# A change to a kernel

A Trainium2 kernel in Tile. Each change is traced through the code before it is run; then its result is given, and at the end why.

## The inputs

The reference program's inputs, by name, type and shape:

~~~text
x: float32 [8, 100, 1024]
ctx_2048: float32 [8, 722, 1024]
L0_attn_Wq: float32 [1024, 1024]
L0_attn_Wk: float32 [1024, 1024]
L0_attn_Wv: float32 [1024, 2048]
L0_attn_Wg: float32 [1024, 2048]
L0_attn_Wo: float32 [2048, 1024]
L0_attn_g_norm_weight: float32 [256]
L0_xattn_wq: float32 [1024, 2048]
L0_xattn_wk: float32 [1024, 512]
L0_xattn_wv: float32 [1024, 512]
L0_xattn_wo: float32 [2048, 1024]
L0_xattn_wk_ctx: float32 [1024, 512]
L0_xattn_wv_ctx: float32 [1024, 512]
L0_xattn_q_norm_w: float32 [128]
L0_xattn_k_norm_w: float32 [128]
L0_ffn_w_gate: float32 [4096, 1024]
L0_ffn_w_up: float32 [4096, 1024]
L0_ffn_w_down: float32 [1024, 4096]
~~~

## The kernel

This version passes the check below. Parts that the changes do not touch are left out, as marked.

~~~python
import math
import concourse.bass as bass
import concourse.tile as tile
from concourse import bass_isa, mybir
from concourse.masks import make_identity
from concourse._compat import with_exitstack
F32 = mybir.dt.float32
FR = mybir.dt.float32r
AF = mybir.ActivationFunctionType
ALU = mybir.AluOpType
PSUM = bass.MemoryType.PSUM
DRAM = bass.MemoryType.DRAM
RED = bass_isa.ReduceOp
P = 128
B, T, D = 8, 100, 1024
NB = 4
N = NB * T
KT = D // P
QT = KT // 2
SC, SH = 722, 362
SN = [SH, SC - SH]
NC = 7
ORDER = (6, 5, 0, 1, 2, 3, 4)
# ... lines 24 to 28 left out
NKV = 4
NHID = 32
UNITS = NHID // 2
NEG = -1.0e30
WARM = 16
LN_EXP = "natural_log_exp_and_others"
@with_exitstack
def decoder_layer(ctx, tc, xT, cT, w1, wo1, w2, wo2, wc, w3, wd, gw, qw, kw, trig, dec, mask, out):
    nc = tc.nc
    def sbuf(name, bufs, side=None):
        return tc.tile_pool(name=name, bufs=bufs, side=side, reuse_waits="tile")
    cp = ctx.enter_context(sbuf("const", 1))
    wp = ctx.enter_context(sbuf("wp", 1))
    dr = ctx.enter_context(tc.tile_pool(name="dr", bufs=1, space=DRAM))
    ps = ctx.enter_context(tc.tile_pool(name="ps", bufs=1, space=PSUM))
    banks = {"a": 3, "s": 4, "v": 1}
    def bank(tag):
        return ps.tile([P, 512], F32, tag=tag, name=tag, bufs=banks[tag])
    def f32(ap):
        return ap.bitcast(F32)
    def bt(ap):
        return ap.rearrange("p (b t) -> p b t", b=NB)
    def split(dst, src):
        return split2(dst[:, 0], dst[:, 1], src)
    def split2(hi, lo, src):
        return nc.scalar.copy(hi, src), nc.vector.tensor_tensor(lo, src, f32(hi), ALU.subtract)
    def load_w(src, w=None, pinned=None):
        st = wp.tile([P, KT * P], F32, tag="wst", name="wst", bufs=3)
        if w is None:
            w = wp.tile([P, 2, KT * P], FR, tag="w", name="w", bufs=4)
        nc.sync.dma_start(out=st, in_=src)
        if pinned:
            with tc.issue_after(pinned[0].ins), tc.issue_after(pinned[1].ins):
                split(w, st)
        else:
            split(w, st)
        return w
    def load_ws(i):
        w = wp.tile([P, 2, KT * P], FR, tag="w", name="w", bufs=4)
        nc.sync.dma_start(out=f32(w), in_=f32(wcd[i]))
        return w
    pin = tc.keep_in_program_order
    def mm3(acc, lh, ll, rh, rl, start, stop, chain=False, pinned=False):
        i = nc.tensor.matmul(acc, lh, rh, start=start, stop=False, skip_group_check=chain)
        if pinned:
            pin(i)
        nc.tensor.matmul(acc, lh, rl, start=False, stop=False, skip_group_check=chain)
        nc.tensor.matmul(acc, ll, rh, start=False, stop=stop, skip_group_check=chain)
    def mmw(acc, w, k, rh, rl, start, stop, pinned=False):
        c = slice(k * P, (k + 1) * P)
        mm3(acc, w[:, 0, c], w[:, 1, c], rh, rl, start, stop, pinned=pinned)
    turn = [0]
    def acc_tag():
        turn[0] += 1
        return "as"[turn[0] % 2]
    def between(todo, k):
        if todo and k in todo:
            todo[k]()
            return True
        return False
    def proj(w, z, n=N, tag="a", todo=None):
        acc = bank(tag)[:, :n]
        for k in range(KT):
            pinned = between(todo, k)
            t = z[k // QT]
            mmw(acc, w, k, t[:, 0, k % QT, :n], t[:, 1, k % QT, :n], k == 0, k == KT - 1, pinned)
        return acc
    def ln_exp():
        tc.keep_in_program_order(nc.scalar.preload_act_table_set(LN_EXP))
    def inv_root(pool, ss, eps, n=N, pin=False, at=None):
        r = pool.tile([P, n], F32, tag="r0", name="r0") if at is None else at
        ln = nc.scalar.activation(r, ss, AF.Ln, bias=eps)
        if pin:
            tc.keep_in_program_order(ln)
        nc.scalar.activation(r, r, AF.Exp, scale=-0.5)
        q = pool.tile([P, n], F32, tag="r1", name="r1")
        nc.scalar.activation(q, r, AF.Square)
        nc.vector.scalar_tensor_tensor(q, ss, eps, q, ALU.add, ALU.mult)
        out = q if at is None else at
        nc.vector.scalar_tensor_tensor(out, q, 3.0, r, ALU.subtract, ALU.mult)
        return out
    def all_red(pool, x, tag, op=RED.add):
        y = pool.tile([P, N], F32, tag=tag, name=tag)
        nc.gpsimd.partition_all_reduce(y, x, P, op)
        return y
    def rope(pool, acc, cosw, sinw, tag="t1", op=ALU.add, swapped=None):
        t1 = pool.tile([P, N], F32, tag=tag, name=tag)
        t2 = pool.tile([P, N], F32, tag="t2", name="t2") if swapped is None else swapped
        h = P // 2
        nc.scalar.copy(t2[0:h], acc[h:P])
        nc.scalar.copy(t2[h:P], acc[0:h])
        nc.vector.tensor_tensor(bt(t1), bt(acc), cosw[:, None, :].to_broadcast([P, NB, T]), ALU.mult)
        nc.vector.tensor_tensor(bt(t2), bt(t2), sinw[:, None, :].to_broadcast([P, NB, T]), ALU.mult)
        nc.vector.tensor_tensor(t1, t1, t2, op)
        return t1
    def tokens_first(pool, acc, copied=True):
        vt = acc
        if copied:
            vt = pool.tile([P, N], F32, tag="vt", name="vt", bufs=1)
            nc.scalar.copy(vt, acc)
        tr = bank("s")
        for b in range(NB):
            nc.tensor.transpose(tr[0:T, b * P:(b + 1) * P], vt[:, b * T:(b + 1) * T], ident)
        return tr[0:T]
    o1d = dr.tile([NH1, P, 2, 2, 2, N], FR, name="o1d")
    qd = dr.tile([NKV, 4, P, B, 2, T], FR, name="qd")
    kd = dr.tile([NKV, P, B, 2, T], FR, name="kd")
    vd = dr.tile([NKV, T, B, 2, P], FR, name="vd")
    o2d = dr.tile([B, P, NKV, 4, 2, T], FR, name="o2d")
    zd = dr.tile([2, P, KT, N], F32, name="zd")
    zd2 = dr.tile([2, P, KT, N], F32, name="zd2")
    wcd = dr.tile([2 * NKV, P, 2, KT * P], FR, name="wcd")
    hd = dr.tile([QT - 1, 7, P, 2, QT, N], FR, name="hd")
    h3d = dr.tile([4, P, 2, QT, N], FR, name="h3d")
    bp = ctx.enter_context(sbuf("big", 2 * KT // QT))
    def big(shape):
        return bp.tile(shape, FR, tag="big", name="big")
    ident = cp.tile([P, P], F32, name="ident")
    make_identity(nc, ident)
    onem = cp.tile([P, P], F32, name="onem")
    nc.vector.memset(onem, 1.0 / D)
    onem7 = cp.tile([P, P], F32, name="onem7")
    nc.vector.memset(onem7, 1.0 / (D - P))
    warm = bank("v")
    for _ in range(WARM):
        nc.tensor.matmul(warm[:, 0:P], onem, onem, start=True, stop=True)
    def const(v, name):
        t = cp.tile([P, 1], F32, name=name)
        nc.vector.memset(t, v)
        return t
    eps_ln = const(1e-5, "eps_ln")
    eps_o = const(256e-5, "eps_o")
    eps_k = const(128e-6, "eps_k")
    rks = []
    for i in range(2):
        rk = cp.tile([P, 6], F32, name=f"rk{i}")
        nc.vector.memset(rk, 1.0)
        rks.append(rk)
    msk = cp.tile([P, 2, T], F32, name="msk")
    wts = cp.tile([P, 4], F32, name="wts")
    gws = cp.tile([P, 2], F32, name="gws")
    kws = cp.tile([P, 1], F32, name="kws")
    tq = cp.tile([P, 2, T], F32, name="tq")
    tk = cp.tile([P, 2, T], F32, name="tk")
    def load_constants(p, trg):
        dcy = p.tile([T, NH1, T], F32, name="dcy", bufs=1)
        nc.sync.dma_start(out=dcy, in_=dec)
        nc.sync.dma_start(out=msk, in_=mask)
        nc.sync.dma_start(out=wts[:, 0:2], in_=gw)
        nc.sync.dma_start(out=wts[:, 2:3], in_=qw)
        nc.sync.dma_start(out=wts[:, 3:4], in_=kw)
        nc.vector.tensor_scalar(gws, wts[:, 0:2], -8.0, None, ALU.mult)
        nc.vector.tensor_scalar(kws, wts[:, 3:4], -0.5 * math.sqrt(P), None, ALU.mult)
        nc.vector.tensor_scalar(tq, trg[:, 2:4], wts[:, 2:3], None, ALU.mult)
        nc.vector.tensor_scalar(tk, trg[:, 2:4], wts[:, 3:4], None, ALU.mult)
        for t in (tq, tk):
            sw = p.tile([P, T], F32, tag="vt", name="sw", bufs=1)
            nc.vector.tensor_copy(sw, t[:, 1])
            nc.vector.tensor_copy(t[0:P // 2, 1], sw[P // 2:P])
            nc.vector.tensor_copy(t[P // 2:P, 1], sw[0:P // 2])
        return dcy
    def out_proj(half, w, load_o, res, yp, ybufs, p, make_z, dst, z, todo=None):
        og = load_o(half)
        y = None
        s1 = p.tile([P, N], F32, tag="s1", name="s1", bufs=2)
        early = {}
        first = 4 if half == 0 else 1
        for ms in [range(first)] + [[m] for m in range(first, KT)]:
            accs = [bank(("aaasaaaa", "sssaaass")[half][m])[:, :N] for m in ms]
            if half == 1 and KT - 1 in ms:
                todo = {QT: lambda: early.update(norm_early(y, s1, p))}
            for c in range(2):
                for m, acc in zip(ms, accs):
                    if half == 1 and m < 3:
                        with tc.high_priority():
                            wt = load_w(w[m, c])
                    else:
                        wt = load_w(w[m, c])
                    for k in range(KT):
                        kt = c * KT + k
                        pinned = between(todo, k) if c == 0 and m == ms[0] else False
                        rh, rl = og(kt)
                        a = acc if len(rh.shape) == 2 else bt(acc)
                        mmw(a, wt, k, rh, rl, kt == 0, kt == 2 * KT - 1, pinned)
            todo = None
            if y is None:
                y = yp.tile([P, KT, N], F32, tag="y", name="y", bufs=ybufs)
            for m, acc in zip(ms, accs):
                rs = yp.tile([P, N], F32, tag="rs", name="rs", bufs=2)
                nc.sync.dma_start(out=rs, in_=res[half, :, m])
                if early:
                    nc.vector.tensor_tensor(rs, rs, early["mean"], ALU.subtract)
                    with tc.high_priority():
                        nc.vector.tensor_tensor(y[:, m], acc, rs, ALU.add)
                else:
                    nc.vector.tensor_tensor(y[:, m], acc, rs, ALU.add)
                    add_up(s1, y, m)
        def whole():
            z.append(make_z(half))
            scaled(y, norm_root(y, s1, p), lambda m: dst[half, :, m], z[half])
        def late():
            norm_late(y, early, p)
            z.append(make_z(half))
            scaled(y, inv_root(p, early["vs"], eps_ln), lambda m: dst[half, :, m], z[half])
        if half == 0:
            return {QT: whole}, y
        sq = squares(y, p, [KT - 1])
        return {QT: lambda: summed(early["delta"], y[:, KT - 1], True, True),
                KT - 1: lambda: (summed(early["var"], early["sq"], True), summed(early["var"], sq, False, True), late())}, y
    def summed(acc, x, start=False, stop=False):
        pin(nc.tensor.matmul(acc, onem, x, start=start, stop=stop, skip_group_check=True))
    def add_up(s1, y, m):
        if m > 0:
            nc.vector.tensor_tensor(s1, y[:, 0] if m == 1 else s1, y[:, m], ALU.add)
    def squares(y, p, ms):
        s2 = None
        for m in ms:
            sq = p.tile([P, y.shape[2]], F32, tag="sq", name="sq", bufs=2)
            nc.scalar.activation(sq, y[:, m], AF.Square)
            if s2 is None:
                s2 = sq
            else:
                s3 = p.tile([P, y.shape[2]], F32, tag="s2", name="s2", bufs=2)
                nc.vector.tensor_tensor(s3, s2, sq, ALU.add)
                s2 = s3
        return s2
    def scaled(y, r, dst, z=None):
        for m in range(KT):
            nc.vector.scalar_tensor_tensor(y[:, m], y[:, m], -0.5, r, ALU.mult, ALU.mult)
            if z is not None:
                split(z[m // QT][:, :, m % QT], y[:, m])
            nc.sync.dma_start(out=dst(m), in_=y[:, m])
    def norm_root(y, s1, p):
        n = y.shape[2]
        mean = bank("s")[:, :n]
        pin(nc.tensor.matmul(mean, onem, s1, start=True, stop=True))
        for m in range(KT):
            nc.vector.tensor_tensor(y[:, m], y[:, m], mean, ALU.subtract)
        var = bank("v")[:, :n]
        nc.tensor.matmul(var, onem, squares(y, p, range(KT)), start=True, stop=True)
        vs = p.tile([P, n], F32, tag="vs", name="vs")
        nc.scalar.copy(vs, var)
        return inv_root(p, vs, eps_ln, n)
    def norm_early(y, s1, p):
        first = KT - 1
        mean, delta, var = bank("s")[:, :N], bank("s")[:, :N], bank("v")[:, :N]
        pin(nc.tensor.matmul(mean, onem7, s1, start=True, stop=True))
        for m in range(first):
            nc.vector.tensor_tensor(y[:, m], y[:, m], mean, ALU.subtract)
        return {"mean": mean, "delta": delta, "var": var, "sq": squares(y, p, range(first))}
    def norm_late(y, e, p):
        def less(ms):
            for m in ms:
                pin(nc.vector.tensor_tensor(y[:, m], y[:, m], e["delta"], ALU.subtract))
        e["vs"] = p.tile([P, N], F32, tag="vs", name="vs")
        nc.scalar.activation(e["vs"], e["delta"], AF.Square)
        less(range(QT))
        pin(nc.vector.tensor_tensor(e["vs"], e["var"], e["vs"], ALU.subtract))
        less(range(QT, KT))
    H = QT * P
    def load_raw(src):
        st = wp.tile([P, KT * P], F32, tag="wst", name="wst", bufs=3)
        if isinstance(src, list):
            for i, s in enumerate(src):
                nc.sync.dma_start(out=st[:, i * H:(i + 1) * H].rearrange("p (u c) -> p u c", u=QT), in_=s)
        else:
            nc.sync.dma_start(out=st, in_=src)
        return st
    def w_split(src, w=None):
        if w is None:
            w = wp.tile([P, 2, KT * P], FR, tag="w", name="w", bufs=4)
        split(w, src)
        return w
    def seven(pool, src0, src1, zb, tags, temp=None, got=None, into=None):
        r0, r1 = load_raw(src0), load_raw(src1)
        a11, a12, a21, a22 = r0[:, :H], r0[:, H:], r1[:, :H], r1[:, H:]
        x, y, z = (bank(t)[:, :N] for t in tags)
        def prod(acc, wt, b, start=True, stop=True):
            t, c = wt
            for k in range(QT):
                e = slice(c * H + k * P, c * H + (k + 1) * P)
                mm3(acc, t[:, 0, e], t[:, 1, e], zb[b][:, 0, k], zb[b][:, 1, k],
                    start and k == 0, stop and k == QT - 1, True)
        def first(acc, name):
            with tc.high_priority():
                if into is not None:
                    nc.vector.tensor_tensor(into[name], acc, into[name], ALU.add)
                    return None
                t = temp()
                nc.scalar.copy(t, acc)
            return t
        def rest(t, acc, name):
            with tc.high_priority():
                t = t if into is None else into[name]
                nc.vector.tensor_tensor(t, acc, t, ALU.add)
            if got is not None:
                got(name, t)
        ta = w_split(r0)
        v = pool.tile([P, 2 * H], F32, tag="ws", name="ws", bufs=1)
        nc.vector.tensor_tensor(v[:, :H], a21, a22, ALU.add)
        nc.vector.tensor_tensor(a21, a11, a21, ALU.subtract)
        nc.vector.tensor_tensor(a11, v[:, :H], a11, ALU.subtract)
        nc.vector.tensor_tensor(v[:, H:], a12, a11, ALU.subtract)
        yield
        prod(x, (ta, 0), "b11")
        p1 = first(x, "c11")
        td = pool.tile([P, 2, H], FR, tag="wd", name="wd", bufs=1)
# ... lines 336 to 359 left out
    def in_turn(units):
        at = sorted((7 * i + 2 * j, i) for i in range(len(units)) for j in range(-1, 7))
        started = {}
        for _, i in at:
            make, then = units[i]
            if i not in started:
                started[i] = make()
            try:
                next(started[i])
            except StopIteration:
                then()
    with sbuf("l1", 2) as p:
        def temp():
            return p.tile([P, N], F32, tag="tp", name="tp", bufs=10)
        zb = {}
        for half in range(2):
            for j in (1, 2):
                zb["b%d%d" % (j, half + 1)] = big([P, 2, QT, N])
            if half == 0:
                st = wp.tile([P, KT * P], F32, tag="wst", name="wst", bufs=3)
                w0 = wp.tile([P, 2, KT * P], FR, tag="w", name="w", bufs=4)
# ... lines 381 to 383 left out
            for k in range(KT):
                xs = temp()
                if half == 0 and k % 2 == 0:
                    c = slice(k * P, (k + 2) * P)
                    split(w0[:, :, c], st[:, c])
                nc.sync.dma_start(out=xs, in_=xT[half, :, k])
                at = split(zb["b%d%d" % (k // QT + 1, half + 1)][:, :, k % QT], xs)
                if half == 1 and k == 5:
                    wk0 = load_w(w1[0, 1], pinned=at)
                    trg = p.tile([P, 4, T], F32, name="trg", bufs=1)
                    nc.sync.dma_start(out=trg, in_=trig)
        x = [[zb["b11"], zb["b21"]], [zb["b12"], zb["b22"]]]
        dcy = load_constants(p, trg)
        def mixed(k):
            if k == 0:
                for name in ("t1", "t2", "t3"):
                    zb[name] = p.tile([P, 2, QT, N], FR, tag="zt", name=name, bufs=3)
# ... lines 401 to 404 left out
            r["t3"] = temp()
            for name, dst, a, b in (("t3", "t3", "b22", "b12"), ("t1", "b12", "b12", "b11"),
                                    ("t2", "b22", "b22", "b12"), ("t4", "b21", "b21", "b22")):
                nc.vector.tensor_tensor(r[dst], r[a], r[b], ALU.subtract)
                if name == "t4":
                    r4.append(r[dst])
                else:
                    split(zb[name][:, :, k], r[dst])
        r4 = []
        HB = ((0, 0), (1, 1), (0, 1), (1, 0))
        qk, v, oo, ss = {}, {}, {}, {}
        def of_qk(half, i, acc):
            qk[half, i] = rope(p, acc, trg[:, 2 * i], trg[:, 2 * i + 1], f"qk{i}", ALU.subtract)
        def of_v(half, blk, acc, copied):
            tr = tokens_first(p, acc, copied)
            v[half, blk] = p.tile([T, NB * P], F32, tag=f"v{blk}", name="vv")
            nc.scalar.copy(v[half, blk], tr)
        def core(h):
            for half in range(2):
                q, k = qk[half, 0], qk[half, 1]
                pf = p.tile([T, NB, T], F32, tag="pf", name="pf")
                s = bt(bank("v")[0:T, :N])
                for b in range(NB):
                    e = slice(b * T, (b + 1) * T)
                    nc.tensor.matmul(s[:, b], k[:, e], q[:, e], start=True, stop=True)
                nc.vector.tensor_tensor(pf, s, dcy[:, h, None, :].to_broadcast([T, NB, T]), ALU.mult)
                ot = p.tile([P, 2, N], F32, tag="ot", name="ot")
                sq = p.tile([P, 2, N], F32, tag="sq", name="sq", bufs=1)
                for blk in range(2):
                    vv = v[half, blk]
                    o = bank("s")[:, :N]
                    for b in range(NB):
                        nc.tensor.matmul(bt(o)[:, b], vv[:, b * P:(b + 1) * P], pf[:, b], start=True, stop=True)
                    nc.scalar.activation(ot[:, blk], o, AF.Copy, scale=gws[:, blk:blk + 1])
                    nc.scalar.activation(sq[:, blk], o, AF.Square)
                nc.vector.tensor_tensor(sq[:, 0], sq[:, 0], sq[:, 1], ALU.add)
                oo[half], ss[half] = ot, all_red(p, sq[:, 0], "ss")
            w = wp.tile([P, 2, KT * P], FR, tag="w", name="w", bufs=4)
            st = load_raw(wc[h])
            nc.scalar.copy(w[:, 0], st)
            nc.scalar.activation(w[:, 1], f32(w[:, 0]), AF.Copy, scale=-1.0)
            nc.sync.dma_start(out=f32(wcd[h]), in_=f32(w))
            nc.gpsimd.dma_start(out=f32(wcd[h])[:, 1], in_=st, accum_op=ALU.add)
        def gated(h, g):
            ln_exp()
            rs = [inv_root(p, ss[half], eps_o, pin=True) for half in range(2)]
            for half, r in enumerate(rs):
                t = oo[half]
                nc.vector.tensor_tensor(t, t, r[:, None, :].to_broadcast([P, 2, N]), ALU.mult)
                for blk in range(2):
                    nc.vector.tensor_tensor(t[:, blk], t[:, blk], g[half, blk], ALU.mult)
                of = p.tile([P, 2, N], FR, tag="of", name="of", bufs=1)
                split2(of, t, t)
                nc.sync.dma_start(out=f32(o1d[h, :, half, :, 0]), in_=f32(of))
                nc.sync.dma_start(out=f32(o1d[h, :, half, :, 1]), in_=t)
        def silu(acc, t=None):
            t = temp() if t is None else t
            nc.scalar.activation(t, acc, AF.Silu)
            return t
        wv = []
        for i in range(2):
            for half in range(2):
                of_qk(half, i, proj((w0, wk0)[i], x[half]))
            wv.append(load_w(w1[0, 2 + i]))
            mixed(i)
        for blk in range(2):
            for half in range(2):
                of_v(half, blk, proj(wv[blk], x[half]), True)
            mixed(2 + blk)
        core(0)
        wg = [load_w(w1[0, 4 + blk]) for blk in range(2)]
        gated(0, {(half, blk): silu(proj(wg[blk], x[half])) for half in range(2) for blk in range(2)})
        zb["t4"] = big([P, 2, QT, N])
        for k in range(QT):
            split(zb["t4"][:, :, k], r4[k])
        C = ("c11", "c22", "c21", "c12")
        def unit(h, i, then):
            c = {}
            return (lambda: seven(p, w1[h, i], w1[h, i + 1], zb, "ass", temp, c.__setitem__),
                    lambda: then(h, [(hb, c[name]) for hb, name in zip(HB, C)]))
        def after_qk(h, c):
            for (half, i), acc in c:
                of_qk(half, i, acc)
        def after_v(h, c):
            for (half, blk), acc in c:
                of_v(half, blk, acc, (half, blk) == HB[3])
            core(h)
        def after_g(h, c):
            gated(h, {hb: silu(acc, None if hb == HB[3] else acc) for hb, acc in c})
        in_turn([unit(h, i, then) for h in range(1, NH1) for i, then in ((0, after_qk), (2, after_v), (4, after_g))])
    def load_o1(half):
        t = [big([P, 2, 2, 2, N]) for _ in range(4)]
        for h in range(NH1):
            nc.sync.dma_start(out=f32(t[h // 2][:, h % 2]), in_=f32(o1d[h, :, half]))
        return lambda k: (t[k // 4][:, k // 2 % 2, k % 2, 0], t[k // 4][:, k // 2 % 2, k % 2, 1])
    z1pool = sbuf("z1", 4)
    z1p = z1pool.__enter__()
    with sbuf("ln1", 1) as p:
        z1, todo = [], None
        for half in range(2):
            todo, _ = out_proj(half, wo1, load_o1, xT, p, 2, p, lambda _: [
                z1p.tile([P, 2, QT, N], FR, tag="z", name="z") for _ in range(2)], zd, z1, todo)
        ws2 = [load_w(w2[0, 0])]
        acc2 = [proj(ws2[0], z1[0], todo=todo)]
    kapool = sbuf("ka", 2, "right")
    ka = kapool.__enter__()
    cz = []
    def load_context(b):
        cz.clear()
        for hf in range(2):
            n = SN[hf]
            z = [big([P, 2, QT, SH]) for _ in range(2)]
            for k in range(0, KT, 2):
                cs = wp.tile([P, KT * P], F32, tag="wst", name="cs", bufs=3)
                cs = cs[:, :2 * n].rearrange("p (k n) -> p k n", k=2)
                nc.sync.dma_start(out=cs, in_=cT[b, :, k:k + 2, hf * SH:hf * SH + n])
                split(z[k // QT][:, :, k % QT:k % QT + 2, :n], cs)
            cz.append(z)
    def context_keys(kv):
        kall = ka.tile([P, 2, SC + T], FR, tag="kall", name="kall")
        wk = load_ws(2 * kv)
        sq = ka.tile([P, SC], F32, tag="ksq", name="ksq", bufs=1)
        ss = ka.tile([P, 6 * P], F32, tag="kss", name="kss", bufs=1)
        row = dr.tile([6, P], F32, tag="row", name="row", bufs=2)
        nc.gpsimd.memset(ss[:, SC:], 1.0)
        def step(hf):
            n, at = SN[hf], slice(hf * SH, hf * SH + SN[hf])
            acc = proj(wk, cz[hf], n)
            nc.scalar.activation(sq[:, at], acc, AF.Square)
            nc.gpsimd.partition_all_reduce(ss[:, at], sq[:, at], P, RED.add)
            nc.scalar.activation(kall[:, 0, at], acc, AF.Copy, scale=kws)
            nc.vector.scalar_tensor_tensor(kall[:, 1, at], acc, kws, f32(kall[:, 0, at]), ALU.mult, ALU.subtract)
            if hf:
                nc.sync.dma_start(out=row.rearrange("c p -> (c p)")[None, :], in_=ss[0:1])
        return step, (kall, row)
    def context_values(kv):
        wv = load_ws(2 * kv + 1)
        vt = ka.tile([P, SC], F32, bufs=1, tag="cvt", name="cvt")
        for hf in range(2):
            copy = nc.scalar.copy if hf == 0 else nc.vector.tensor_copy
            copy(vt[:, hf * SH:hf * SH + SN[hf]], proj(wv, cz[hf], SN[hf]))
        return vt
    early = []
    with sbuf("l2", 2) as p:
        for kv in range(NKV):
            for i0, i1 in ((0, 4), (4, 6)) if kv == 0 else ((0, 2), (2, 4), (4, 6)):
                if (kv, i0) == (0, 4):
                    load_context(0)
                ws = [ws2.pop() if ws2 else load_w(w2[kv, i]) for i in range(i0, i1)]
                if (kv, i0) in ((1, 2), (2, 2)):
                    step, kept = context_keys(kv - 1)
                    early.append(kept)
                if (kv, i0) in ((1, 2), (2, 0), (2, 2), (3, 0)):
                    step(i0 == 0)
                for half in range(2):
                    bs = slice(half * NB, (half + 1) * NB)
                    for i in range(i0, i1):
                        acc = acc2.pop() if acc2 else proj(ws[i - i0], z1[half])
                        if i == 5:
                            tr = tokens_first(p, acc).rearrange("p (b d) -> p b d", b=NB)
                            vs = p.tile([T, NB, 2, P], FR, tag="vs", name="vs", bufs=1)
# ... lines 566 to 568 left out
                        sq = p.tile([P, N], F32, tag="sq", name="sq")
                        nc.scalar.activation(sq, acc, AF.Square)
                        ss = all_red(p, sq, "ss")
                        tb = tq if i < 4 else tk
                        t = rope(p, acc, tb[:, 0], tb[:, 1], swapped=bank("s")[:, :N])
                        r = inv_root(p, ss, eps_k, at=bank("s")[:, :N])
                        nc.vector.scalar_tensor_tensor(
                            t, t, -0.5 if i < 4 else -0.5 * math.sqrt(P), r, ALU.mult, ALU.mult)
                        d = p.tile([P, NB, 2, T], FR, tag="d", name="d", bufs=3)
# ... lines 578 to 582 left out
    with sbuf("cx", 2) as p, sbuf("c1", 1) as p1:
        ph = p1.tile([P, NC, N], FR, name="ph")
        pl = p1.tile([P, NC, N], FR, name="pl")
        valls = [p1.tile([P, NC, 2, P], FR, name=f"vall{i}") for i in range(2)]
        for t in [ph[:, 0], pl[:, 0]] + [v[:, 6] for v in valls]:
            nc.gpsimd.memset(f32(t), 0.0)
        for b in range(B):
            if b > 0:
                load_context(b)
            for kv in range(NKV):
# ... lines 593 to 602 left out
                q = p.tile([P, 4, 2, T], FR, tag="q", name="q")
# ... lines 604 to 606 left out
                for c0, c1, rows in ((0, 3, P), (3, 5, P), (5, 6, C5)):
                    tr = bank("s")
                    for c in range(c0, c1):
                        nc.tensor.transpose(tr[0:rows, (c - c0) * P:(c - c0 + 1) * P], vt[:, c * P:c * P + rows], ident)
                    src = tr[0:rows, 0:(c1 - c0) * P].rearrange("p (c d) -> p c d", d=P)
                    split2(vall[0:rows, c0:c1, 0], vall[0:rows, c0:c1, 1], src)
                rr = p.tile([P, 6], F32, tag="rr", name="rr")
                with nc.allow_non_contiguous_dma("a row turned into a column"):
                    nc.sync.dma_start(out=rr, in_=row.rearrange("c p -> p c"))
                r0 = p.tile([P, 6], F32, tag="rr0", name="rr0")
                nc.scalar.activation(r0, rr, AF.Ln, bias=eps_k)
                nc.scalar.activation(r0, r0, AF.Exp, scale=-0.5)
                r1 = p.tile([P, 6], F32, tag="rr1", name="rr1")
                nc.vector.tensor_tensor(r1, r0, r0, ALU.mult)
                nc.vector.scalar_tensor_tensor(r1, rr, eps_k, r1, ALU.add, ALU.mult)
                rk = rks[kv % 2]
                nc.vector.scalar_tensor_tensor(rk[:, 0:5], r1[:, 0:5], 3.0, r0[:, 0:5], ALU.subtract, ALU.mult)
                nc.vector.scalar_tensor_tensor(rk[0:C5, 5:6], r1[0:C5, 5:6], 3.0, r0[0:C5, 5:6], ALU.subtract, ALU.mult)
                s = p1.tile([P, NC, N], F32, tag="s", name="s")
                mx = p.tile([P, N], F32, tag="mx", name="mx")
                def part(ap, c):
                    ap = bt(ap)
                    return ap[0:R6, :, T6:] if c == 6 else ap
                for j, c in enumerate(ORDER):
                    rows, n, t0 = (R6, N6, T6) if c == 6 else (P, N, 0)
                    sp = bank("s")[0:rows, :n]
                    kh, kl = (kall[:, i, c * P:c * P + rows] for i in range(2))
                    mm3(bt(sp), kh, kl, q[:, :, 0, t0:], q[:, :, 1, t0:], True, True)
                    sc = s[0:rows, j, :n]
                    if c >= 5:
                        nc.vector.scalar_tensor_tensor(
                            bt(sc), bt(sp), rk[:, 5:6] if c == 5 else 1.0,
                            msk[0:rows, c - 5, None, t0:].to_broadcast([rows, 4, T - t0]), ALU.mult, ALU.add)
                    else:
                        nc.scalar.activation(sc, sp, AF.Copy, scale=rk[:, c:c + 1])
# ... lines 642 to 646 left out
                sm = p.tile([P, N], F32, tag="mx", name="sm")
                for j0, j1 in ((0, 1), (1, 3), (3, 5), (5, 7)):
                    if j0 == 0:
                        e = s[0:R6, 0, :N6]
                        nc.vector.tensor_tensor(bt(e), bt(e), part(mb, 6), ALU.subtract)
                        hl = ph[0:R6, 0, :N6], pl[0:R6, 0, :N6]
                    else:
                        e = s[:, j0:j1]
                        nc.vector.tensor_tensor(e, e, mb[:, None, :].to_broadcast([P, j1 - j0, N]), ALU.subtract)
                        hl = ph[:, j0:j1], pl[:, j0:j1]
                    nc.scalar.activation(e, e, AF.Exp)
                    split2(*hl, e)
                    for j in range(max(j0, 2), j1):
                        nc.vector.tensor_tensor(sm, s[:, 1] if j == 2 else sm, s[:, j], ALU.add)
                    if j0 == 1:
                        s6 = part(sm, 6)
                        nc.vector.tensor_tensor(s6, s6, bt(s[0:R6, 0, :N6]), ALU.add)
                sb = all_red(p, sm, "mb")
                ov = bank("v")[:, :N]
                for j in (1, 0, 2, 3, 4, 5, 6):
                    c = ORDER[j]
# ... lines 668 to 671 left out
                r = p.tile([P, N], F32, bufs=1, tag="r0", name="r0")
                nc.scalar.activation(r, sb, AF.Ln)
                nc.scalar.activation(r, r, AF.Exp, scale=-1.0)
                nc.vector.tensor_tensor(sb, sb, r, ALU.mult)
                nc.vector.scalar_tensor_tensor(r, sb, 2.0, r, ALU.subtract, ALU.mult)
                of = p.tile([P, N], F32, bufs=1, tag="ofs", name="ofs")
                nc.vector.scalar_tensor_tensor(of, ov, -1.0, r, ALU.mult, ALU.mult)
                oh = p.tile([P, 4, 2, T], FR, bufs=1, tag="oh", name="oh")
                split2(oh[:, :, 0], oh[:, :, 1], bt(of))
                nc.sync.dma_start(out=f32(o2d[b, :, kv]), in_=f32(oh))
    def load_o2(half):
        t = [big([P, NB, 4, 2, T]) for _ in range(NKV)]
        for g in range(NKV):
            nc.sync.dma_start(
                out=f32(t[g]).rearrange("p b h l t -> p b (h l t)"),
                in_=f32(o2d[half * NB:(half + 1) * NB, :, g]).rearrange("b p h l t -> p b (h l t)"))
        return lambda k: (t[k // 4][:, :, k % 4, 0], t[k // 4][:, :, k % 4, 1])
    kapool.__exit__(None, None, None)
    fp = ctx.enter_context(sbuf("fp", 1, "right"))
    z2p = ctx.enter_context(sbuf("z2", 1, "right"))
    zb = {}
    def z_tile():
        return z2p.tile([P, 2, QT, N], FR, tag="z", name="z", bufs=3)
    def f_tile():
        return fp.tile([P, 2, QT, N], FR, tag="f", name="f")
    b12 = f_tile()
    def make_z2(half):
        return [b12 if half == 1 else z_tile(), z_tile()]
    def mixed2(y):
        for name in ("t1", "t2", "t3", "t4"):
            zb[name] = big([P, 2, QT, N])
        def put(name, j, a, b):
            t = y2p.tile([P, N], F32, tag="mix", name="mix", bufs=3)
            nc.vector.tensor_tensor(t, a, b, ALU.subtract)
            split(zb[name][:, :, j], t)
            return t
        for j in range(QT):
            r = []
            for k in (j, QT + j):
                r.append(y2p.tile([P, N], F32, tag="rs", name="rs", bufs=2))
                nc.sync.dma_start(out=r[-1], in_=zd2[0, :, k])
            t2 = put("t2", j, y[:, QT + j], put("t1", j, y[:, j], r[0]))
            put("t3", j, y[:, QT + j], y[:, j])
            put("t4", j, r[1], t2)
    with sbuf("lnp2", 1) as p:
        z2, todo = [], None
        for half in range(2):
            todo, y = out_proj(half, wo2, load_o2, zd, y2p, 1, p, make_z2, zd2, z2, todo)
        w0 = load_w(w3[0, 0])
        acc3 = [proj(w0, z2[0], tag=acc_tag(), todo=todo)]
        mixed2(y)
    zb["b11"], zb["b21"], zb["b22"] = z2[0][0], z2[0][1], z2[1][1]
    sppool = sbuf("sp", 1, "right")
    sp = sppool.__enter__()
    def temp():
        return sp.tile([P, N], F32, tag="s", name="s", bufs=10)
    C = ("c11", "c12", "c21", "c22")
    ws = [[w0 if i == part == 0 else load_w(w3[i, part]) for part in range(2)] for i in range(2)]
    gs = {}
    for half in range(2):
        for i in range(2):
            ag, au = [acc3.pop() if acc3 else proj(w, z2[half], tag=acc_tag()) for w in ws[i]]
            t = temp()
            nc.scalar.activation(t, ag, AF.Silu)
            nc.vector.tensor_tensor(t, t, au, ALU.mult)
            gs[C[2 * i + half]] = t
    y2pool.__exit__(None, None, None)
    ffpool = sbuf("ff", 1)
    ff = ffpool.__enter__()
    ORDER7 = ("b11", "b21", "b22", "t1", "t3", "t2", "t4")
    gates, hid = {}, {}
    def gated_block(u, name, acc):
        if u not in hid:
            hid[u] = ff.tile([P, 4, N], F32, tag="r", name="r")
        r = hid[u]
        at = r[:, C.index(name)]
        if acc is None:
            nc.vector.tensor_copy(at, gs[name])
        else:
            nc.vector.tensor_tensor(at, acc, gates[u, name], ALU.mult)
        done[u] = done.get(u, 0) + 1
        if done[u] == 4:
            combine(u, r)
    done = {}
    def combine(u, r):
        h = ff.tile([P, 7, N], FR, tag="h", name="h")
# ... lines 758 to 763 left out
        t = ff.tile([P, 4, N], F32, tag="t", name="t")
        pairs = r.rearrange("p (i x) n -> p i x n", x=2)
        nc.vector.tensor_tensor(t[:, 0:2], pairs[:, :, 1], r[:, 0:2], ALU.subtract)
        nc.vector.tensor_tensor(t[:, 2], r[:, 3], t[:, 0], ALU.subtract)
        nc.vector.tensor_tensor(t[:, 3], r[:, 2], t[:, 2], ALU.subtract)
        split2(h[:, 3:7], t, t)
        split2(h[:, 1:3], r[:, 2:4], r[:, 2:4])
        split2(h[:, 0], r[:, 0], r[:, 0])
        to = lambda a, b, l: f32(hd[q, a:b, :, l, j]).rearrange("c p n -> p c n")
        nc.sync.dma_start(out=to(0, 7, 0), in_=f32(h))
        nc.sync.dma_start(out=to(0, 1, 1), in_=r[:, 0:1])
        nc.sync.dma_start(out=to(1, 3, 1), in_=r[:, 2:4])
        nc.sync.dma_start(out=to(3, 7, 1), in_=t)
    def gate_unit(u):
        def got(name, acc):
            t = temp() if name == "c12" else acc
            nc.scalar.activation(t, acc, AF.Silu)
            gates[u, name] = t
        return lambda: seven(fp, w3[2 * u, 0], w3[2 * u + 1, 0], zb, "ass", temp, got), lambda: None
    def up_unit(u):
        return (lambda: seven(fp, w3[2 * u, 1], w3[2 * u + 1, 1], zb, "ass", temp,
                              lambda name, acc: gated_block(u, name, acc)), lambda: after_up(u))
    pools = []
    def after_up(u):
# ... lines 788 to 791 left out
        elif u == UNITS - 1:
# ... lines 793 to 797 left out
            hk_slots.append(lambda: hk.tile([P, 2, QT, N], FR, tag="h", name="h", bufs=2))
            slots[0:0] = hk_slots * 2
    slots = [f_tile, z_tile, z_tile] + [lambda: big([P, 2, QT, N])] * 4 + [z_tile]
    down_order = ("b11", "b21", "t2", "t3", "t1", "t4", "b22")
    chunk, hk_slots = {}, []
    y2 = []
    def next_slot():
        slots.append(slots.pop(0))
        return slots[-1]()
    def load_chunk(q, names):
        for name in names:
            chunk[q, name] = next_slot()
            load = nc.sync.dma_start(out=f32(chunk[q, name]), in_=f32(hd[q, ORDER7.index(name)]))
            if q > 0:
                tc.keep_in_program_order(load)
    def load_y(pool):
        for _ in range(2):
            m = 2 * len(y2)
            y2.append(pool.tile([P, 2, 2 * N], F32, tag="y", name="y", bufs=2))
            for half in range(2):
                nc.sync.dma_start(out=y2[-1][:, :, half * N:(half + 1) * N], in_=zd2[half, :, m:m + 2])
    class rows:
        shape = (P, KT, N)
        def __init__(self, half):
            self.at = slice(half * N, (half + 1) * N)
        def __getitem__(self, key):
            return y2[key[1] // 2][:, key[1] % 2, self.at]
    def down_w(q, m):
        w = wd[q * QT:(q + 1) * QT, m // QT].rearrange("u p c -> p u c")
        c = m % QT * 2 * P
        return [w[:, :, c + i * P:c + (i + 1) * P] for i in range(2)]
    def load_last(i):
        z3.append([next_slot() for _ in range(2)])
        for k in range(2):
            tc.keep_in_program_order(nc.sync.dma_start(out=f32(z3[i][k]), in_=f32(h3d[2 * k + i])))
    def down_unit(q, m):
        def loads():
            if q < QT - 2:
                parts = {2: down_order[0:2], 4: down_order[2:4]}
                load_chunk(q + 1, parts.get(m, ()))
            elif m in (2, 4):
                load_last(m // 4)
            if m == 0:
                load_chunk(q, down_order[1:] if q == 0 else down_order[4:])
        def make():
            into = {"c%d%d" % (i + 1, j + 1): y2[m // 2][:, i, j * N:(j + 1) * N] for i in range(2) for j in range(2)}
            z = Operands(q)
            steps = seven(fp, down_w(q, m), down_w(q, m + 1), z, "ass", into=into)
            def run():
                for i, _ in enumerate(steps):
                    if i == 0:
                        loads()
                    yield
            return run()
        return make, lambda: None
    class Operands:
        def __init__(self, q):
            self.q = q
        def __getitem__(self, name):
            return chunk[self.q, name]
    def norm_last(y, s1, p, dst):
        first = KT - 2
        pair = lambda i: y2[i][:, :, y.at]
        wide = lambda ap: ap[:, None, :].to_broadcast([P, 2, N])
        mean, delta, var = bank("s")[:, :N], bank("s")[:, :N], bank("v")[:, :N]
        accs = [bank(acc_tag())[:, :N] for _ in range(2)]
        def prods(i, ks):
            for k in ks:
                t = z3[1][k // QT]
                mmw(accs[i], ws[first + i], k, t[:, 0, k % QT], t[:, 1, k % QT], k == 0, k == KT - 1, k == ks[0])
        def add_block(i):
            m = first + i
            f = (KT - 1) / first
            pin(nc.vector.scalar_tensor_tensor(y[:, m], mean, -f, y[:, m], ALU.mult, ALU.add))
            pin(nc.vector.tensor_tensor(y[:, m], y[:, m], accs[i], ALU.add))
            q = p.tile([P, N], F32, tag="s2", name="s2", bufs=2)
            nc.scalar.activation(q, y[:, m], AF.Square)
            return q
        prods(0, range(QT))
        pin(nc.tensor.matmul(mean, onem7, s1, start=True, stop=True))
        prods(0, range(QT, KT))
        f = (KT - 1) / first
        sqs = []
        for i in range(first // 2):
            nc.vector.scalar_tensor_tensor(pair(i), wide(mean), -f, pair(i), ALU.mult, ALU.add)
            sqs.append(p.tile([P, 2, N], F32, tag="sw", name="sw", bufs=3))
            nc.scalar.activation(sqs[-1], pair(i), AF.Square)
        pin(nc.vector.tensor_tensor(sqs[0], sqs[0], sqs[1], ALU.add))
        q6 = add_block(0)
        pin(nc.vector.tensor_tensor(sqs[0], sqs[0], sqs[2], ALU.add))
        prods(1, range(KT))
        q7 = add_block(1)
        pin(nc.vector.tensor_tensor(sqs[1][:, 0], sqs[0][:, 0], sqs[0][:, 1], ALU.add))
        summed(delta, y[:, KT - 2], start=True)
        summed(var, q6, start=True)
        summed(delta, y[:, KT - 1], stop=True)
        summed(var, sqs[1][:, 0])
        summed(var, q7, stop=True)
        less = lambda i: pin(nc.vector.tensor_tensor(pair(i), pair(i), wide(delta), ALU.subtract))
        less(0)
        vs = p.tile([P, N], F32, tag="vs", name="vs")
        nc.scalar.activation(vs, delta, AF.Square)
        less(1)
        pin(nc.vector.tensor_tensor(vs, var, vs, ALU.subtract))
        less(2)
        less(3)
        scaled(y, inv_root(p, vs, eps_ln), dst)
    for name in C:
        gated_block(0, name, None)
# ... lines 907 to 910 left out
    slots = [slot for slot in slots if slot not in hk_slots]
    ln_exp()
    with sbuf("ln3", 1, "right") as lnp:
        ws, todo = [], {}
        for half in range(2):
            y = rows(half)
            s1 = lnp.tile([P, N], F32, tag="s1", name="s1", bufs=2)
            for m in range(KT if half == 0 else KT - 2):
                if half == 0:
# ... lines 920 to 922 left out
                    ws.append(w_split(load_raw(down_w(QT - 1, m)), w))
                acc = proj(ws[m], z3[half], tag=acc_tag(), todo=todo.pop(m, None))
                nc.vector.tensor_tensor(y[:, m], y[:, m], acc, ALU.add)
                add_up(s1, y, m)
            dst = lambda m, half=half: out[:, m, half * N:(half + 1) * N]
            if half == 0:
                kept = {}
                def centred(y=y, s1=s1):
                    mean = bank("s")[:, :N]
                    pin(nc.tensor.matmul(mean, onem, s1, start=True, stop=True))
                    for m in range(KT):
                        nc.vector.tensor_tensor(y[:, m], y[:, m], mean, ALU.subtract)
                    kept["sq"] = squares(y, lnp, range(KT))
                def whole(y=y, dst=dst):
                    var = bank("v")[:, :N]
                    pin(nc.tensor.matmul(var, onem, kept["sq"], start=True, stop=True))
                    scaled(y, inv_root(lnp, var, eps_ln), dst)
                todo = {0: {QT: centred}, QT: {0: whole}}
        norm_last(y, s1, lnp, dst)
def _chunks(w, n):
    import numpy as np
    K, M = w.shape
    a = w.reshape(K // (n * P), n, P, M // P, P)
    return np.ascontiguousarray(a.transpose(3, 0, 2, 1, 4)).reshape(M // P, K // (n * P), P, n * P)
# ... lines 947 to 965 left out
def kernel(**inputs):
# ... lines 967 to 992 left out
    for name, arr in ins.items():
        arr = np.ascontiguousarray(arr)
        arrays["in_" + name] = arr
        args.append(nc.dram_tensor("in_" + name, arr.shape, mybir.dt.from_np(arr.dtype), kind="ExternalInput").ap())
    args.append(nc.dram_tensor("out_y", (P, KT, 2 * N), F32, kind="ExternalOutput").ap())
# ... lines 998 to 1003 left out
~~~

## The check

Each version is built for the chip and then run in the instruction-level simulator with its race detector on. The run must end, and the outputs must be finite and agree with the reference within bounds. A version can fail by a data race, a semaphore race, a deadlock, NaN or inf, wrong values, a read of memory that it has not written, or a refusal by the build. The simulator fills memory that was never written with NaN and refuses most reads of bytes that still belong to an earlier tile. Tile gives a tile its slot at its first write; tiles of one tag take their slots in the order in which the code first writes them, while other ready work may be reordered; a deadlock over slots is found when the kernel is built. The race detector takes semaphore waits and drains, with what follows from them, as order. Queue order serves between TensorE's matmuls and transposes, except in the row-tile case below; on another engine it does not order a compute instruction's write after an earlier compute instruction's read, whatever the distance. It also counts as data races, when nothing orders them, two engines on one PSUM bank and 32-partition quadrant, reads included; two matmuls from different row tiles of one tiling mode into one bank and quadrant; and two Pool instructions in which different Q7 cores both read or both write the same 16 partitions, the cores being counted from each operand's start partition. A wait on an engine's compute instruction covers its earlier compute instructions. Most reads of SBUF or PSUM bytes last written under another tensor's name are refused, padding included.

## Change 1, to the kernel above

~~~diff
--- before.py
+++ after.py
@@ -187,7 +187,7 @@
             nc.vector.tensor_copy(t[0:P // 2, 1], sw[P // 2:P])
             nc.vector.tensor_copy(t[P // 2:P, 1], sw[0:P // 2])
         return dcy
-    def out_proj(half, w, load_o, res, yp, ybufs, p, make_z, dst, z, todo=None):
+    def out_proj(half, w, load_o, res, yp, ybufs, p, make_z, dst, z, steps={}):
         og = load_o(half)
         y = None
         s1 = p.tile([P, N], F32, tag="s1", name="s1", bufs=2)
@@ -195,22 +195,18 @@
         first = 4 if half == 0 else 1
         for ms in [range(first)] + [[m] for m in range(first, KT)]:
             accs = [bank(("aaasaaaa", "sssaaass")[half][m])[:, :N] for m in ms]
+            todo = steps.get(ms[0])
             if half == 1 and KT - 1 in ms:
                 todo = {QT: lambda: early.update(norm_early(y, s1, p))}
             for c in range(2):
                 for m, acc in zip(ms, accs):
-                    if half == 1 and m < 3:
-                        with tc.high_priority():
-                            wt = load_w(w[m, c])
-                    else:
-                        wt = load_w(w[m, c])
+                    wt = load_w(w[m, c])
                     for k in range(KT):
                         kt = c * KT + k
                         pinned = between(todo, k) if c == 0 and m == ms[0] else False
                         rh, rl = og(kt)
                         a = acc if len(rh.shape) == 2 else bt(acc)
                         mmw(a, wt, k, rh, rl, kt == 0, kt == 2 * KT - 1, pinned)
-            todo = None
             if y is None:
                 y = yp.tile([P, KT, N], F32, tag="y", name="y", bufs=ybufs)
             for m, acc in zip(ms, accs):
@@ -223,15 +219,29 @@
                 else:
                     nc.vector.tensor_tensor(y[:, m], acc, rs, ALU.add)
                     add_up(s1, y, m)
+        kept = {}
+        def centre():
+            kept["mean"] = bank("s")[:, :N]
+            pin(nc.tensor.matmul(kept["mean"], onem, s1, start=True, stop=True))
+        def less(ms):
+            for m in ms:
+                nc.vector.tensor_tensor(y[:, m], y[:, m], kept["mean"], ALU.subtract)
+            sq = squares(y, p, ms)
+            if "sq" in kept:
+                nc.vector.tensor_tensor(sq, sq, kept["sq"], ALU.add)
+            kept["sq"] = sq
         def whole():
+            var = bank("v")[:, :N]
+            pin(nc.tensor.matmul(var, onem, kept["sq"], start=True, stop=True))
             z.append(make_z(half))
-            scaled(y, norm_root(y, s1, p), lambda m: dst[half, :, m], z[half])
+            scaled(y, inv_root(p, var, eps_ln), lambda m: dst[half, :, m], z[half])
         def late():
             norm_late(y, early, p)
             z.append(make_z(half))
             scaled(y, inv_root(p, early["vs"], eps_ln), lambda m: dst[half, :, m], z[half])
         if half == 0:
-            return {QT: whole}, y
+            return {0: {QT: centre}, 1: {QT: lambda: less(range(QT))}, 2: {QT: lambda: less(range(QT, KT))},
+                    4: {QT: whole}}, y
         sq = squares(y, p, [KT - 1])
         return {QT: lambda: summed(early["delta"], y[:, KT - 1], True, True),
                 KT - 1: lambda: (summed(early["var"], early["sq"], True), summed(early["var"], sq, False, True), late())}, y
@@ -500,7 +510,7 @@
     z1pool = sbuf("z1", 4)
     z1p = z1pool.__enter__()
     with sbuf("ln1", 1) as p:
-        z1, todo = [], None
+        z1, todo = [], {}
         for half in range(2):
             todo, _ = out_proj(half, wo1, load_o1, xT, p, 2, p, lambda _: [
                 z1p.tile([P, 2, QT, N], FR, tag="z", name="z") for _ in range(2)], zd, z1, todo)
@@ -714,7 +724,7 @@
             put("t3", j, y[:, QT + j], y[:, j])
             put("t4", j, r[1], t2)
     with sbuf("lnp2", 1) as p:
-        z2, todo = [], None
+        z2, todo = [], {}
         for half in range(2):
             todo, y = out_proj(half, wo2, load_o2, zd, y2p, 1, p, make_z2, zd2, z2, todo)
         w0 = load_w(w3[0, 0])
~~~

### Trace

1. Hunks in diff order.
 - Signature: `todo=None` becomes `steps={}`.
 - Loop: `todo = steps.get(ms[0])`; the `high_priority` branch around `load_w` (tags `wst`, `w`) and `todo = None` go.
 - New closures `centre`, `less` and a new `whole`: an "s" bank for the mean, the "v" bank for the variance, tags `sq` and `s2` of pool `p` (two slots each), and `r0`, `r1` through `inv_root`.
 - Half 0 now returns steps for blocks 0, 1, 2 and 4 of half 1, where it used to return one step for block 0.
 - Both callers start with `{}`.

2. Dispatch. For half 0 `steps` is `{}`, so `steps.get(0)` is `None` and `between` returns False. For half 1 every `ms` holds one m because `first` is 1, so m = 0, 1, 2, 4 each find their dict and run it at c = 0, k = QT = 4. Block 7 takes the `norm_early` dict. The dict that half 1 returns is keyed by k and goes to `proj(..., todo=todo)`, as `proj` expects. Each lambda closes over the y and s1 of its own call, so half 0's closures keep half 0's y. Dispatch is sound.

3. Does dropping `with tc.high_priority()` remove an order? It sets scheduling priority only. `load_w` still allocates `wst` and `w` and performs the DMA and the split; Tile derives the semaphores from those accesses. No dependency goes with the block.

4. Operands. In `less`, `y[:, m]` is in SBUF and `kept["mean"]` in PSUM: one PSUM input for the Vector instruction, within the Trainium skill's PSUM page limit of one. In `whole`, `inv_root(p, var, eps_ln)` reads `var` by `activation` on Scalar and again in `scalar_tensor_tensor(q, ss, eps, q, ...)`, where only `ss` is in PSUM. The output dtype is F32 in SBUF. The pass that copied to `vs` is gone, and `var` stays live until that Vector read. Operands are legal.

5. Banks in half 1. Tags for m = 0 to 7 are s, s, s, a, a, a, s, s. The mean of `centre` is allocated after block 0's acc and before block 1's. Up to block 2 the "s" tag holds acc 0, mean, acc 1 and acc 2, which is four of four. Blocks 3 and 4 use "a", two of three. `var` takes the only "v" bank at block 4, and `norm_early` takes "v" again at block 7, after `inv_root` can have read it. TensorE can therefore reach block 4 without freeing an "s" bank; the bank count alone does not stop it.

6. In the second call `ybufs` is 1. Half 1's y is first written after block 0 by `nc.vector.tensor_tensor(y[:, m], acc, rs, ALU.add)`, while half 0's y is still used by `less` at blocks 1 and 2 and by `scaled` at block 4. Does that close a cycle? The new y's write must wait for `scaled`, which waits for the var matmul in block 4. By step 5 the matmuls up to there need no evacuation, and the Vector work for the old y is separate ready work that may be scheduled ahead. The `rs` tag has two slots, so the rs of block 2 waits as well, but only the blocked adds use it. This is a strong pressure and not shown to be a cycle. The first call has `ybufs` 2 and does not meet it.

7. The slots of `s2` in `squares`. For a range of four blocks, the first m gives `s2 = sq`, and each later m runs `s3 = p.tile(..., tag="s2", ..., bufs=2)` and `nc.vector.tensor_tensor(s3, s2, sq, ALU.add)`. So `less(range(QT))`, m = 0 to 3, makes three tiles:
 - tile 1 at m = 1, slot 0;
 - tile 2 at m = 2, reading tile 1, slot 1;
 - tile 3 at m = 3, reading tile 2, slot 0, since tile 1's last reader was tile 2's add.
 `"sq" in kept` is False, so tile 3 becomes `kept["sq"]`.

8. Now `less(range(QT, KT))`, m = 4 to 7. At m = 4, `s2 = sq`. At m = 5, tile 4 takes slot 1, because tile 2's last reader, tile 3's add, is behind it. At m = 6, tile 5 is written by an add that reads tile 4. Which slot is free?
 - Slot 1 holds tile 4, and the very instruction that would write tile 5 reads it, so tile 4 is released only after that instruction.
 - Slot 0 holds tile 3, whose remaining reader is `nc.vector.tensor_tensor(sq, sq, kept["sq"], ALU.add)`. There `sq` is the value returned by `squares`, which is tile 6, written at m = 7 from tile 5.
 So tile 5 waits for tile 3's release, that for the final add, that for tile 6, and that for tile 5. The cycle closes.

9. Can reordering open it? Tiles of one tag are first written in code order, so tile 6 cannot pass tile 5, and data dependence forbids it as well. The final add cannot run early because its first operand is tile 6. Does the `sq` tag offer a way out? Its two slots at m = 4 and 5 are released by tile 4's add, so `sq` is not the obstacle, and no `sq` slot serves an `s2` tile. The old `squares(y, p, range(KT))` chain kept only the running sum, so two slots alternated; here a third live value is asked of two slots.

10. The cycle lies in `ln1`, the first `out_proj` pair, so it is met before the pressure of step 6. It does not depend on timing. Left-out lines do not enter it.

11. Weighing: the only certain fault is the `s2` cycle of steps 7 to 9, with the single y buffer of the second call as a lesser doubt behind it. A wait for a slot that can never be released should be found when the kernel is built, as a deadlock. The forecast is a deadlock over slots.

Verdict before the run: it deadlocks (chance of passing: 3 in 100).

### Result

The version deadlocked.

~~~text
DeadlockException: Deadlock detected!
Tile s2_5042 (needed by I-5043, InstTensorTensor from kernel.py::262) is waiting for a slot of tag 's2' (without tag= or offset=, a tile's tag is its name) of pool 'ln1' (bufs=2); all of that tag's slots are held by s2_4965, s2_5038.
Tile w_5492 (needed by I-5494, InstTensorCopy from kernel.py::54) is waiting for a slot of tag 'w' (without tag= or offset=, a tile's tag is its name) of pool 'wp' (bufs=4); all of that tag's slots are held by w_5159, w_5231, w_5391, w_5457.
Tile wst_5593 (needed by I-5595, InstDMACopy from kernel.py::59) is waiting for a slot of tag 'wst' (without tag= or offset=, a tile's tag is its name) of pool 'wp' (bufs=3); all of that tag's slots are held by wst_5491, wst_5583, wst_5588.
If the tiles on a line above must be live at the same time, raise bufs= for their tag or give some of them another tag.
  line 1008, in kernel: with tile.TileContext(nc, schedule_with_timeline_sim=True) as tc:
~~~

## Trying a fix

Steps 7 to 9 found this fault: in pool `ln1` with `bufs=2`, `s2_5042` is tile 5, waiting on `s2_4965` (tile 3) and `s2_5038` (tile 4). Seeding the second chain with `kept["sq"]` removes the third live sum without more space.

~~~diff
--- before.py
+++ after.py
@@ -227,8 +227,5 @@
             for m in ms:
                 nc.vector.tensor_tensor(y[:, m], y[:, m], kept["mean"], ALU.subtract)
-            sq = squares(y, p, ms)
-            if "sq" in kept:
-                nc.vector.tensor_tensor(sq, sq, kept["sq"], ALU.add)
-            kept["sq"] = sq
+            kept["sq"] = squares(y, p, ms, kept.get("sq"))
         def whole():
             var = bank("v")[:, :N]
@@ -251,6 +248,5 @@
         if m > 0:
             nc.vector.tensor_tensor(s1, y[:, 0] if m == 1 else s1, y[:, m], ALU.add)
-    def squares(y, p, ms):
-        s2 = None
+    def squares(y, p, ms, s2=None):
         for m in ms:
             sq = p.tile([P, y.shape[2]], F32, tag="sq", name="sq", bufs=2)
~~~

Tile 4 becomes tile 3 plus the square of block 4, so tile 3 is released at once and two slots alternate through block 7. No buffer grows, and other callers keep the default `None`. The remaining risk is step 6: with `ybufs` 1, half 1's adds wait for `scaled` at block 4. The banks suffice for the matmuls up to there, unless the pinned `var` matmul is held behind those adds. Chance of passing: 77 in 100.

The patched version passed the check.

The run confirms that the build finds slots for every tile and that the simulated outputs agree; the patched version was not run on a chip. It cures the fault for the check: `kept.get("sq")` enters the second chain at m = 4, as in the old single chain. It gives up only the second chain's independence of the first sum. The single y buffer of step 6 built as well, and the check reported no other fault.

## Why change 1 failed

The deciding rule is Tile's way of releasing tiles: a slot is held until its tile's last use, here a read, and a new tile of the same tag cannot be written before a slot is free. The error message names the waiting tile and the tiles that hold the slots, not the readers that hold them back. Its lines on `w` and `wst` are no separate faults: the patch changes neither tag, and the patched version builds.

Before the change, `norm_root` called `squares(y, p, range(KT))` once. That one chain kept only its running sum, so two `s2` slots could alternate.

On a chip. The build stops while the instructions are being ordered, so no program exists and nothing reaches a chip.

The trace in hindsight. Steps 7 to 9 decided it and hold. The message names that tag, pool and `bufs=2`. The doubt in step 6, the single y buffer of the second `out_proj` pair, is settled: the patched version keeps `y2p, 1` and the same steps for blocks 0, 1, 2 and 4, and it builds and passes. Step 5's bank count is borne out by the same pass. The deciding steps did not rest on left-out lines.

To carry over. When one chained sum is cut into two calls that share a rotating tag, count the partial result kept from the first call as a live tile during the second, and check where its last reader stands against the next tile of that tag.
